# A change to a kernel

A Trainium2 kernel in raw Bass. Each change is traced through the code before it is run; then its result is given, and at the end why.

## The inputs

From the reference program:

~~~python
kernel_name = 'mk_prb_d1_jaxref_r4_92c536'
~~~

The reference program's inputs, by name, type and shape:

~~~text
L0_attn_x: float32 [4, 1024, 256]
L0_attn_W_qkv: float32 [256, 768]
L0_attn_b_qkv: float32 [768]
L0_attn_W_out: float32 [256, 256]
L0_attn_b_out: float32 [256]
L0_ffn_w_gate: float32 [16, 256]
L0_ffn_w1_e: float32 [16, 128, 256]
L0_ffn_w3_e: float32 [16, 128, 256]
L0_ffn_w2_e: float32 [16, 256, 128]
L0_ffn_w1_s: float32 [256, 256]
L0_ffn_w3_s: float32 [256, 256]
L0_ffn_w2_s: float32 [256, 256]
~~~

## The kernel

This version passes the check below. Parts that the changes do not touch are left out, as marked.

~~~python
from contextlib import ExitStack
import numpy as np
import concourse.bass as bass
from concourse import mybir
F32 = mybir.dt.float32
BF16 = mybir.dt.bfloat16
I32, U32 = mybir.dt.int32, mybir.dt.uint32
ALU = mybir.AluOpType
ACT = mybir.ActivationFunctionType
AX = mybir.AxisListType
P = 128
B, T, C = 4, 1024, 256
N = B * T
H, D = 16, 16
NT = N // P
TPB = T // P
CC = C // P
E, F = 16, 128
NS = 2
G, TOPG, TOPK = 4, 2, 4
NX = N * TOPK // P + E
EPS = 1e-5
ROPE_BASE = 10000.0
HG = 4
NG = B * H // HG
GR = HG * D
QH = T // 2
VW = D + 1
Q_PART = [0, 0, 0, 1, 1, 2]
K_PART = [0, 1, 2, 0, 1, 0]
TERMS = len(Q_PART)
KR = TERMS * D
MR = 3
SCALE = D ** -0.5
def need(eng, sem, n):
    if isinstance(n, int) and n <= 0:
        return
    eng.wait_ge(sem, n)
def wait_alone(eng, sem, n, passed):
    eng.wait_ge(sem, n)
    eng.sem_inc(passed, 1)
class Chain:
    def __init__(self, eng, sem, passed=None):
        self.eng, self.sem, self.passed, self.base, self.n = eng, sem, passed, 0, 0
    def link(self, ins):
        self.n += 1
        ins.then_inc(self.sem, 1)
        self.follow(self.passed)
    def link_alone(self, ins, passed):
        self.n += 1
        ins.then_inc(self.sem, 1)
        self.follow(passed)
    def follow(self, passed):
        if passed is None:
            self.eng.wait_ge(self.sem, self.base + self.n)
        else:
            wait_alone(self.eng, self.sem, self.base + self.n, passed)
def rounds(eng, n, emit):
    emit(0)
    with eng.Fori(1, n) as j:
        emit(j)
def steps(eng, n, per, total, work):
    deepest = max(lag for lag, _ in work)
    def round_(j, count=per):
        for s in range(count):
            for lag, part in work:
                k = j * per + s - lag
                if isinstance(k, int) and not 0 <= k < total:
                    continue
                part(k, (s - lag) % per, j + (s - lag) // per)
    round_(0)
# ... lines 72 to 78 stand in the diff
        ps = lambda n, s: ctx.enter_context(nc.psum_tensor(n, s, F32))
        sem = lambda n: ctx.enter_context(nc.semaphore(n))
        xs = sb("xs", [P, NT, C])
        wsb = sb("wsb", [P, CC, W])
        brow = sb("brow", [1, W])
        brest = sb("brest", [1, W])
        bparts = [sb(f"bpart{n}", [1, W], BF16) for n in range(3)]
        bias3 = sb("bias3", [3, W], BF16)
# ... lines 87 to 94 stand in the diff
        std = sb("std", [P, NT])
        rstd = sb("rstd", [P, NT])
        nwt = sb("nwt", [P, NT])
# ... lines 98 to 105 left out
        vst = sb("vst", [P, 2, H, VW])
        lg = sb("lg", [P, NT, E])
        gb = {n: sb("g_" + n, sh) for n, sh in dict(
            ex=[P, TPB, E], sc=[P, TPB, E], hi=[P, TPB * G, 2], lo=[P, TPB * G, 2], m1=[P, TPB * G],
# ... lines 110 to 123 stand in the diff
        xn_ok, xT_ok, xt_ok = sem("xn_ok"), sem("xT_ok"), sem("xt_ok")
        qk_ok, qks_ok, vg_ok, vs_ok = sem("qk_ok"), sem("qks_ok"), sem("vg_ok"), sem("vs_ok")
        rc_ok, rs_ok, qr_ok, qrT_ok = sem("rc_ok"), sem("rs_ok"), sem("qr_ok"), sem("qrT_ok")
        p1_ok, r1_ok, p2_ok, p3_ok = sem("p1_ok"), sem("r1_ok"), sem("p2_ok"), sem("p3_ok")
        st_out = [sem(f"st_out{i}") for i in range(2)]
# ... lines 129 to 135 stand in the diff
        TURN, PROJ, ROT, BACK, SPLIT = 1, 2, 3, 5, 6
        @block.sync
        def _(sp):
            sp.dma_start(brow[:, 0:3 * C], b_qkv.rearrange("(a c) -> a c", a=1)).then_inc(b_in, 16)
            sp.dma_start(xs[:, 0:TPB, :], x_tiles[0]).then_inc(x_in[0], 16)
            sp.dma_start(wsb[:], w_qkvg.rearrange("(c p) n -> p c n", p=P)).then_inc(w_in, 16)
            for b in range(1, B):
                sp.dma_start(xs[:, b * TPB:(b + 1) * TPB, :], x_tiles[b]).then_inc(x_in[b], 16)
            sp.dma_start(ropesb[:], rope.rearrange("(n p) a d -> p n a d", p=P)).then_inc(c_in, 16)
            sp.wait_ge(bp_ok, 3)
            for n in range(3):
                sp.dma_start(bias3[n:n + 1, :], bparts[n][:]).then_inc(b3_in, 16)
            def store_xn(k, t, b):
                sp.wait_ge(xn_ok, k + 1)
                sp.dma_start(s_xn[bass.ds(k * P, P), :], xn[:, t % 2, :]).then_inc(xn_out[t % 2], 16)
            def store_v(k, t, b):
# ... lines 152 to 157 stand in the diff
                sp.wait_ge(p3_ok, k + 1)
                sp.wait_ge(p2_ok, k + 1)
                for part in range(3):
                    for blk in range(4):
                        heads = slice((blk % 2) * H // 2, (blk % 2 + 1) * H // 2)
                        if blk < 2:
                            dst = s_q[hh, bass.ds(b, 1), part, :, heads, :]
                        else:
                            dst = s_k[bass.ds(b, 1), part, :, heads, hh * QH:(hh + 1) * QH]
                        sp.dma_start(dst.rearrange("b d h t -> (b h) d t"), stg[:, hh, part, blk, :])\
# ... lines 168 to 175 stand in the diff
            own = Chain(pool, pool_own)
            own.link(nc.gpsimd.memset(ident[:], 0.0))
            nc.gpsimd.affine_select(out=ident[:], in_=ident[:], compare_op=ALU.not_equal, fill=1.0, base=0,
# ... lines 179 to 188 stand in the diff
                pool.wait_ge(qks_ok, k + 1)
                need(pool, qr_ok, k - 1)
                src = qks[:, sl, :].rearrange("p (h d) -> p h d", d=D)
                dst = rs[:, sl, :].rearrange("p (h d) -> p h d", d=D)
                sn = ropesb[:, t, 1:2, :]
                hd = D // 2
                nc.gpsimd.tensor_tensor(dst[:, :, 0:hd], src[:, :, hd:D],
                                        sn[:, :, 0:hd].to_broadcast([P, 2 * H, hd]), ALU.mult)
                nc.gpsimd.tensor_tensor(dst[:, :, hd:D], src[:, :, 0:hd],
                                        sn[:, :, hd:D].to_broadcast([P, 2 * H, hd]), ALU.mult).then_inc(rs_ok, 1)
                nc.gpsimd.tensor_tensor(rc[:, sl, :].rearrange("p (h d) -> p h d", d=D), src,
                                        ropesb[:, t, 0:1, :].to_broadcast([P, 2 * H, D]), ALU.mult).then_inc(rc_ok, 1)
# ... lines 201 to 205 left out
            steps(pool, B, TPB, NT, [(PROJ, sines), (SPLIT, part3)])
        @block.vector
        def _(dve):
# ... lines 209 to 211 left out
            dve.wait_ge(bp_ok, 1)
# ... lines 213 to 215 left out
            dve.wait_ge(bp_ok, 2)
            dve.wait_ge(brest_ok, 1)
            v.tensor_tensor(bparts[2][:], brest[:], bparts[1][:], ALU.subtract).then_inc(bp_ok, 1)
# ... lines 219 to 265 left out
            def normalise(k, t, b):
# ... lines 267 to 269 left out
                v.tensor_scalar(xn[:, t % 2, :], pick(xs[:, bass.ds(k, 1), :]),
                                pick(mv[:, bass.ds(k, 1), 0:1]), rstd[:, bass.ds(k, 1)],
# ... lines 272 to 284 left out
            def routing(k, t, b):
                if t == 2:
                    own.base, own.n = setup + ROOT_LINKS + b * ROUTE_LINKS, 0
                for piece in {2: (0, 1), 3: (2,), 4: (3,), 5: (4, 5), 6: (6,), 7: (7,)}.get(t, ()):
                    route(nc, dve, own, gb, keep, b, piece, ex_ok, ex_used, sel_ok, passed_dve)
                assert t != TPB - 1 or own.n == ROUTE_LINKS, own.n
            steps(dve, B, TPB, NT, [(0, normalise), (0, other_stats), (BACK, rest), (ROT, rotate), (TPB, routing)])
# ... lines 292 to 298 stand in the diff
            act.wait_ge(b0_ok, 1)
            nc.scalar.activation(bparts[0][:], brow[:], ACT.Copy).then_inc(bp_ok, 1)
            act.wait_ge(brest_ok, 1)
            nc.scalar.activation(bparts[1][:], brest[:], ACT.Copy).then_inc(bp_ok, 1)
            act.wait_ge(ones_ok, 2)
            act.wait_ge(var_ok, 1)
            nc.scalar.activation(std[:, 0:TPB], var[:, 0:TPB], ACT.Sqrt).then_inc(std_ok, 1)
            def root(k, t, b):
                if isinstance(k, int) and t == 6:
                    act.wait_ge(var_ok, 2)
                    nc.scalar.activation(std[:, TPB:NT], var[:, TPB:NT], ACT.Sqrt).then_inc(std_ok, 1)
            def turn(k, t, b):
                act.wait_ge(xT_ok, k + 1)
                need(act, vg_ok, k - 1)
                nc.scalar.activation(xt[:, t % 2, :, :], pT[t % 2][:, 0:C].rearrange("p (c n) -> p c n", c=CC),
                                     ACT.Copy).then_inc(xt_ok, 1)
            def take(k, t, b):
                act.wait_ge(qk_ok, k + 1)
                need(act, qr_ok, k - 1)
                nc.scalar.activation(qks[:, t % 2, :], pQ[t % 2][:, :], ACT.Copy).then_inc(qks_ok, 1)
                act.wait_ge(vg_ok, k + 1)
                need(act, v_out[t % 2], (b * TPB // 2 + t // 2) * 16)
                nc.scalar.activation(vst[:, t % 2, :, 0:D],
                                     pV[t % 2][:, 0:C].rearrange("p (h d) -> p h d", d=D), ACT.Copy)\
                    .then_inc(vs_ok, 1)
                nc.scalar.activation(lg[:, bass.ds(k, 1), :], pV[t % 2][:, C:C + E].unsqueeze(1), ACT.Copy)\
                    .then_inc(lg_ok, 1)
                if t == TPB - 1:
                    act.wait_ge(lg_ok, k + 1)
                    need(act, ex_used, b)
                    nc.scalar.activation(gb["ex"][:], lg[:, bass.ds(b * TPB, TPB), :], ACT.Exp, scale=-1.0)\
                        .then_inc(ex_ok, 1)
            def part1(k, t, b):
                act.wait_ge(qrT_ok, k + 1)
                if t % 4 == 0:
                    need(act, st_out[t // 4], b * 12 * 16)
                c0 = (t % 4) * P
                nc.scalar.activation(stg[:, t // 4, 0, :, c0:c0 + P],
                                     pR[t % 2][:, :].rearrange("p (k n) -> p k n", k=4), ACT.Copy)\
                    .then_inc(p1_ok, 1)
            def part2(k, t, b):
                act.wait_ge(r1_ok, k + 1)
# ... lines 341 to 349 stand in the diff
            pe.wait_ge(ones_ok, 1)
            pe.wait_ge(w_in, 16)
            pe.wait_ge(b3_in, 48)
            def turn(k, t, b):
                pe.wait_ge(xn_ok, k + 1)
                need(pe, xt_ok, k - 1)
                for c in range(CC):
                    mm = pe.transpose(pT[t % 2][:, c * P:(c + 1) * P], xn[:, t % 2, c * P:(c + 1) * P], ident[:])
                mm.then_inc(xT_ok, 1)
            def project(k, t, b):
                pe.wait_ge(xt_ok, k + 1)
                need(pe, qks_ok, k - 1)
                pe.matmul(pQ[t % 2][:, :], ones3[:], bias3[:, 0:2 * C], start=True, stop=False)
                for c in range(CC):
                    mm = pe.matmul(pQ[t % 2][:, :], xt[:, t % 2, c, :], wsb[:, c, 0:2 * C],
                                   start=False, stop=(c == CC - 1))
                mm.then_inc(qk_ok, 1)
                need(pe, lg_ok, k - 1)
                pe.matmul(pV[t % 2][:, 0:C + E], ones3[:], bias3[:, 2 * C:W], start=True, stop=False)
                for c in range(CC):
                    mm = pe.matmul(pV[t % 2][:, 0:C + E], xt[:, t % 2, c, :], wsb[:, c, 2 * C:W],
                                   start=False, stop=(c == CC - 1))
                mm.then_inc(vg_ok, 1)
            def back(k, t, b):
                pe.wait_ge(qr_ok, k + 1)
                need(pe, r1_ok, k - 1)
                for blk in range(4):
                    mm = pe.transpose(pR[t % 2][:, blk * P:(blk + 1) * P], qr[:, t % 2, blk * P:(blk + 1) * P],
# ... lines 378 to 395 stand in the diff
    v = nc.vector
    tt = lambda o, x, y, op: own.link(v.tensor_tensor(o, x, y, op))
    bc = lambda a, shape: a.to_broadcast(shape)
    hi, lo, gs = gb["hi"], gb["lo"], gb["gs"]
    rows = bass.ds(b * TPB, TPB)
# ... lines 401 to 436 left out
        own.link(v.tensor_reduce(gb["cnt"][:], gb["a"][:, :, PAD:], AX.X, ALU.add))
        own.link(v.tensor_scalar(gb["cnt"][:], gb["cnt"][:], -1.0, float(TOPK), ALU.mult, ALU.add))
    if piece == 5:
# ... lines 440 to 443 left out
        v.tensor_copy(keep["sel"][:, rows, :], gb["a"][:, :, PAD:]).then_inc(sel_ok, 1)
# ... lines 445 to 460 left out
    for sh, src, dst in ((1, name, "c"), (2, "c", "ex2"), (4, "ex2", "c"), (8, "c", "ms")):
# ... lines 462 to 464 left out
KC = T // P
# ... lines 466 to 473 left out
def plan_counters(nc, own, plan, s_idx, zero_out, counters_ok):
    g = nc.gpsimd
    own.link(g.memset(plan["zero"][:], 0.0))
    g.dma_start(s_idx.rearrange("(p n) a -> p (n a)", p=P), plan["zero"][:]).then_inc(zero_out, 16)
# ... lines 478 to 480 left out
    own.link(g.tensor_copy(plan["tile"][:], plan["itile"][:]))
    g.tensor_scalar(plan["filled"][:], plan["tile"][:, 0:NT], float(P), 0.0, ALU.mult, ALU.add)        .then_inc(counters_ok, 1)
def plan_counts(nc, own, plan, keep, counters_ok, nt_ok):
    full = [P, E, NT]
    own.eng.wait_ge(counters_ok, 1)
    own.link(nc.vector.tensor_tensor(plan["full"][:], keep["tot"][:].unsqueeze(2).to_broadcast(full),
                                     plan["filled"][:].unsqueeze(1).to_broadcast(full), ALU.is_gt))
    nc.vector.tensor_reduce(plan["nt"][:], plan["full"][:], AX.X, ALU.add).then_inc(nt_ok, 1)
def plan_offsets(nc, own, plan, nt_ok, sums_ok):
    g = nc.gpsimd
    wait_alone(own.eng, nt_ok, 1, own.passed)
    for sh, src, dst in ((1, "nt", "c0"), (2, "c0", "c1"), (4, "c1", "c0"), (8, "c0", "c1")):
        own.link(g.tensor_copy(plan[dst][:, 0:sh], plan[src][:, 0:sh]))
        own.link(g.tensor_tensor(plan[dst][:, sh:E], plan[src][:, sh:E], plan[src][:, 0:E - sh], ALU.add))
    own.link(g.tensor_tensor(plan["off"][:], plan["c1"][:], plan["nt"][:], ALU.subtract))
    own.link(g.tensor_scalar(plan["off"][:], plan["off"][:], float(P), 0.0, ALU.mult, ALU.add))
    own.eng.sem_inc(sums_ok, 1)
def plan_places(nc, own, plan, keep):
    g = nc.gpsimd
    shape = [P, NT, TOPK, E]
    own.link(g.tensor_tensor(plan["pos"][:], keep["pre"][:], plan["off"][:].unsqueeze(1).to_broadcast([P, NT, E]),
                             ALU.add))
    own.link(g.tensor_tensor(plan["prod"][:], keep["mk"][:], plan["pos"][:].unsqueeze(2).to_broadcast(shape),
                             ALU.mult))
    halve(nc, own, plan["prod"][:], E)
    own.link(g.tensor_copy(keep["where"][:].rearrange("p (n k) -> p n k", k=TOPK), plan["prod"][:, :, :, 0]))
def plan_tiles(nc, own, plan, keep, sums_ok):
    shape = [1, NX, E]
    own.eng.wait_ge(sums_ok, 1)
    own.link(nc.vector.tensor_tensor(plan["le"][:], plan["c1"][0:1, :].unsqueeze(1).to_broadcast(shape),
                                     plan["tile"][0:1, :].unsqueeze(2).to_broadcast(shape), ALU.is_le))
    own.link(nc.vector.tensor_reduce(plan["eidf"][:], plan["le"][:], AX.X, ALU.add))
# ... lines 513 to 525 stand in the diff
        mp = sb("mp", [P, 2, 3, 16], BF16)
        mrow = sb("mrow", [48, 2, P], BF16)
        osb = sb("osb", [P, QH])
        rec = sb("rec", [P, 16])
        on = sb("on", [P, 2, 4, HG, D])
        identb = sb("identb", [P, P], BF16)
        ident = sb("ident_b", [P, P])
        pm = [ctx.enter_context(nc.psum_tensor(f"pm{i}", [P, 2, 512], F32)) for i in range(2)]
# ... lines 534 to 541 stand in the diff
        mrow_in = [sem(f"mrow_in{i}") for i in range(2)]
        osb_ok, rec_ok = sem("osb_ok"), sem("rec_ok")
        o_out = [sem(f"o_out{i}") for i in range(2)]
        pool_own, passed = sem("pool_own_b"), sem("passed_b")
        plan = {n: sb("p_" + n, sh, d) for n, sh, d in (
# ... lines 547 to 551 left out
        counters_ok, nt_ok, sums_ok, plan_dve = sem("counters_ok"), sem("nt_ok"), sem("sums_ok"), sem("plan_dve")
        plan_out = [sem(f"plan_out{i}") for i in range(2)]
        block = ctx.enter_context(nc.Block())
# ... lines 555 to 558 left out
        FIRST = AHEAD + 1
        FIRST_ROWS = 18
        before = [sum(len(uses(i)) for i in range(k)) for k in range(QUADS + 1)]
        PER = before[QUADS]
        def place(g, k, i):
            return FIRST + g * PER + before[k] + i
# ... lines 565 to 585 stand in the diff
            def store(use, half, j, gg):
                sp.wait_ge(mx_free, use + 1)
# ... lines 588 to 595 stand in the diff
                    g = j * 2 + gg
                    need(sp, st_ok, g * 64)
                    load(1 - gg, (g + 1) % NG)
                    need(sp, pv_ok, g * QUADS)
                    if gg == 0:
                        load_v(1, j, 1)
                    else:
                        load_v(0, (j + 1) % (NG // 2), 0)
                    if gg == 1:
                        store(place(g, 2, 2), 1, j, 0)
                    elif not (isinstance(j, int) and j == 0):
                        store(place(g, 2, 2), 1, j - 1, 1)
                    rows(place(g, ROWS1, 2), 1, gg)
                    store(place(g, 10, 2), 0, j, gg)
                    rows(place(g, ROWS0, 2), 0, 1 - gg)
                    if isinstance(g, int) and g == 1:
                        weights()
            def weights():
                w_in = keep["w_in"]
                sp.dma_start(keep["w13"][:], w13.rearrange("(c p) e n -> p c e n", p=P)).then_inc(w_in, 16)
                sp.dma_start(keep["w2"][:], w2).then_inc(w_in, 16)
                sp.dma_start(keep["w_out"][:], w_out.rearrange("(c p) n -> p c n", p=P)).then_inc(w_in, 16)
                sp.dma_start(keep["b_out"][:], b_out.rearrange("(a c) -> a c", a=1).to_broadcast([P, C]))\
# ... lines 619 to 625 left out
        def _(pool):
            own = Chain(pool, pool_own, passed)
            own.link(nc.gpsimd.memset(ident[:], 0.0))
            nc.gpsimd.affine_select(out=ident[:], in_=ident[:], compare_op=ALU.not_equal, fill=1.0, base=0,
                                    pattern=[[-1, P]], channel_multiplier=1).then_inc(id_ok, 1)
# ... lines 631 to 636 stand in the diff
            def split(n, half, last_use):
                own.base, own.n = start + n * 4, 0
                wait_alone(pool, mx_free, last_use + 1, passed)
# ... lines 640 to 644 left out
            def send(n, sl, uses):
                if not (isinstance(uses, int) and uses == 0):
                    wait_alone(pool, plan_out[sl], 64 * uses, passed)
                nc.gpsimd.tensor_copy(plan["slot"][:, sl, :], keep["where"][:, bass.ds(n * TOPK, TOPK)])\
                    .then_inc(slot_ok, 1)
                nc.gpsimd.tensor_copy(plan["data"][:, sl:sl + 1], plan["tok"][:, bass.ds(n, 1)]).then_inc(slot_ok, 1)
                wait_alone(pool, slot_ok, 2 * (n + 1), passed)
                for k in range(TOPK):
                    pool.indirect_dma_start(
                        out=s_idx, out_offset=bass.IndirectOffsetOnAxis(ap=plan["slot"][:, sl, k:k + 1], axis=0),
                        in_=plan["data"][:, sl:sl + 1], in_offset=None).then_inc(plan_out[sl], 16)
            split(0, 0, 15)
            plan_offsets(nc, planned, plan, nt_ok, sums_ok)
            def body(j):
                for gg in range(2):
                    g = j * 2 + gg
                    for half in (1, 0):
                        i = gg * 2 + 1 - half
                        split(2 * g + 2 - half, half, place(g, SWITCH - 1 if half else SWITCH + 7, 1))
# ... lines 664 to 669 stand in the diff
                        else:
                            for n in (2 * i - 4, 2 * i - 3):
                                send(n, n % 2, n // 2)
            rounds(pool, NG // 2, body)
            for i in range(2):
                wait_alone(pool, plan_out[i], 64 * NT // 2, passed)
        @block.scalar
        def _(act):
            def body(j):
                for gg in range(2):
                    g = j * 2 + gg
                    for k in range(QUADS):
                        q = g * QUADS + k
                        need(act, pv_ok, q - 1)
                        for i in range(4):
                            act.wait_ge(st_ok, q * 4 + i + 1)
                            nc.scalar.activation(pr[:, (k % 2) * 4 + i, :], pst[i % 2][:, :], ACT.Exp, scale=SCALE)\
                                .then_inc(exp_ok, 1)
                            if k % 8 == 1 and i == 1:
                                u = 2 * g + k // 8 - 1
                                if not (isinstance(u, int) and u < 0):
                                    take_o(u, (k // 8 + 1) % 2)
# ... lines 692 to 706 stand in the diff
                                        AX.X, ALU.max).then_inc(mx_free, 1)
            def maxrows(use, slot, half, sent):
                dve.wait_ge(mx_full, use + 1)
                need(dve, mrow_in[half], 16 * sent)
                nc.vector.tensor_copy(mrow[:, half, :], pm[slot][0:48, 0, 0:P]).then_inc(mx_free, 1)
            def normalise(use, slot, half, u, outs):
                dve.wait_ge(mx_full, use + 1)
                o = pm[slot][:, 0, :].rearrange("p (m w) -> p m w", w=32)
                nc.vector.reciprocal(rec[:].unsqueeze(2), o[:, :, D:VW]).then_inc(rec_ok, 1)
                dve.wait_ge(rec_ok, u + 1)
                need(dve, o_out[half], outs * 16)
# ... lines 718 to 726 stand in the diff
                    maximum(use, use % 2, n // 16, n % 16)
            def body(j):
                for gg in range(2):
                    g = j * 2 + gg
                    for k in range(QUADS):
                        if k in (SWITCH, SWITCH + 8):
                            need(dve, mp_ok, 2 * g + 1 + k // 8)
                        if isinstance(j, int) and gg == 0 and k == 9:
                            plan_tiles(nc, planned, plan, keep, sums_ok)
                        for i, what in enumerate(uses(k)):
                            use = place(g, k, i)
                            slot = (FIRST + before[k] + i) % 2
                            if what == "out":
                                u = 2 * g + k // 8 - 1
                                half = (k // 8 + 1) % 2
                                if isinstance(u, int) and u < 0:
                                    dve.wait_ge(mx_full, use + 1)
                                    nc.vector.memset(rec[:], 1.0).then_inc(mx_free, 1)
                                    continue
                                normalise(use, slot, half, u, g - (1 if half else 0))
                            elif what == "rows":
                                half = 1 if k == ROWS1 else 0
                                maxrows(use, slot, half, g if half else g + 1)
                            else:
                                maximum(use, slot, what // 16, what % 16)
# ... lines 752 to 754 left out
        def _(pe):
            def scores_max(buf, task, slot, use):
                for kk in range(2):
                    max_half(buf, task, slot, use, kk)
            def max_half(buf, task, slot, use, kk):
                half, h, qi = task // 16, task % 16 // 4, task % 4
                if kk == 0:
                    need(pe, mx_free, use - 1)
                mm = pe.matmul(pm[slot][:, kk, :], qt[buf][0:KR, half, h, qi * P:(qi + 1) * P],
                               kt[buf][0:KR, h, kk * 512:(kk + 1) * 512], start=True, stop=True)
                if kk == 1:
                    mm.then_inc(mx_full, 1)
            def turn_rows(slot, use, half, n):
                need(pe, mx_free, use - 1)
# ... lines 769 to 771 left out
            def turn_out(slot, use, u):
                need(pe, mx_free, use - 1)
                pe.wait_ge(osb_ok, u + 1)
                for n in range(4):
                    mm = pe.transpose(pm[slot][:, 0, n * P:(n + 1) * P], osb[:, n * P:(n + 1) * P], ident[:])
                mm.then_inc(mx_full, 1)
            def scores(buf, half, kc, h, s):
                need(pe, exp_ok, s - 1)
                pe.matmul(pst[h % 2][:, :], kt[buf][0:KR + MR, h, kc * P:(kc + 1) * P],
                          qt[buf][0:KR + MR, half, h, :], start=True, stop=True)\
                    .then_inc(st_ok, 1)
            def pv(buf, k, q, u):
# ... lines 784 to 786 left out
                for h in range(HG):
                    mm = pe.matmul(po[k // 8][32 * h:32 * h + VW, :], vt[buf][:, k % 8, h * VW:(h + 1) * VW],
                                   pr[:, (k % 2) * 4 + h, :], start=(k % 8 == 0), stop=(k % 8 == 7),
# ... lines 790 to 803 stand in the diff
                    for k in range(QUADS):
                        q = g * QUADS + k
                        half, kc = k // 8, k % 8
                        if k == 0:
                            pe.wait_ge(mrow_in[0], 16 * (g + 1))
                            pe.wait_ge(v_in[gg], 16 * (j + 1))
# ... lines 810 to 815 stand in the diff
                        slots = [(FIRST + before[k] + i) % 2 for i in range(len(us))]
                        scores(gg, half, kc, 0, 4 * q)
                        scores(gg, half, kc, 1, 4 * q + 1)
# ... lines 819 to 821 left out
                        scores(gg, half, kc, 2, 4 * q + 2)
                        max_half(mbuf, us[1], slots[1], place(g, k, 1), 1)
                        scores(gg, half, kc, 3, 4 * q + 3)
                        if not (isinstance(q, int) and q == 0):
                            pb, pk = (gg, k - 1) if k else (1 - gg, QUADS - 1)
                            pv(pb, pk, q - 1, 2 * g + pk // 8 if k else 2 * g - 1)
                        if len(us) == 3:
                            if us[2] == "out":
                                u = 2 * g + k // 8 - 1
                                if isinstance(u, int) and u < 0:
# ... lines 832 to 841 left out
            end = FIRST + NG * PER
            turn_out(end % 2, end, 2 * NG - 1)
def stage_c(nc, s_xn, s_idx, s_y, keep):
    PER, HALF = 8, 4
    with ExitStack() as ctx:
        sb = lambda n, s, d=F32: ctx.enter_context(nc.sbuf_tensor(n, s, d))
        sem = lambda n: ctx.enter_context(nc.semaphore(n))
        w13, w2, eid = keep["w13"], keep["w2"], keep["eid"]
# ... lines 850 to 859 left out
        pT, pG, pH, pY = ([ctx.enter_context(nc.psum_tensor(f"c_{n}{i}", [P, 512], F32)) for i in range(2)]
                          for n in ("pT", "pG", "pH", "pY"))
        id_ok, idf_in, idT_ok, idx_ok, slot_ok = (sem("c_" + n) for n in ("id_ok", "idf_in", "idT_ok", "idx_ok", "slot_ok"))
# ... lines 863 to 866 left out
        pool_own, passed = sem("pool_own_c"), sem("passed_c")
# ... lines 868 to 870 left out
        def _(sp):
            sp.dma_start(idf[:], s_idx.rearrange("(q a p) o -> a q (p o)", q=2, p=P)).then_inc(idf_in, 16)
            def store(k, t, j):
                sp.wait_ge(ys_ok, k + 1)
                sp.dma_start(s_y[bass.ds(k * P, P), :], ys[:, t % 4, :]).then_inc(y_out[t % 4], 16)
# ... lines 876 to 879 left out
        def _(pool):
            own = Chain(pool, pool_own)
            own.link(nc.gpsimd.memset(ident[:], 0.0))
            nc.gpsimd.affine_select(out=ident[:], in_=ident[:], compare_op=ALU.not_equal, fill=1.0, base=0,
                                    pattern=[[-1, P]], channel_multiplier=1).then_inc(id_ok, 1)
            pool.wait_ge(idx_ok, 1)
            def gather(k, t, j):
                half = t // HALF
                if t % HALF == 0:
                    if not isinstance(j, int):
                        for i in range(HALF):
                            wait_alone(pool, g_in[t + i], 16 * j, passed)
                    nc.gpsimd.tensor_copy(slot[:, half, :], idx[:, bass.ds(k, HALF)]).then_inc(slot_ok, 1)
                    wait_alone(pool, slot_ok, 2 * j + half + 1, passed)
                if not isinstance(j, int):
                    wait_alone(pool, xT_ok, k - PER + 1, passed)
# ... lines 896 to 901 left out
        def _(act):
            def turned(k, t, j):
                act.wait_ge(xT_ok, k + 1)
                need(act, gu_ok, k - 1)
                nc.scalar.activation(xt[:, t % 2, :, :], pT[t % 2][:, 0:C].rearrange("p (c n) -> p c n", c=CC),
                                     ACT.Copy).then_inc(xt_ok, 1)
# ... lines 908 to 933 left out
        def _(pe):
            pe.wait_ge(id_ok, 1)
# ... lines 936 to 947 left out
            def turn(k, t, j):
                pe.wait_ge(g_in[t], 16 * (j + 1))
                need(pe, xt_ok, k - 1)
                for c in range(CC):
                    mm = pe.transpose(pT[t % 2][:, c * P:(c + 1) * P], xg[:, t, c * P:(c + 1) * P], ident[:])
                mm.then_inc(xT_ok, 1)
            def up(k, t, j):
                pe.wait_ge(xt_ok, k + 1)
                need(pe, hb_ok, k - 1)
                for c in range(CC):
                    mm = pe.matmul(pG[t % 2][:, 0:2 * F], xt[:, t % 2, c, :],
                                   w13[:, c, chosen(t), :].rearrange("p a n -> p (a n)"),
                                   start=(c == 0), stop=(c == CC - 1))
                mm.then_inc(gu_ok, 1)
# ... lines 962 to 972 left out
def stage_d(nc, x, s_xn, s_o, s_y, out, keep):
    PER, BUF = 8, 8
    used = lambda t, j, n: j * PER // n + t // n
    with ExitStack() as ctx:
        sb = lambda n, s, d=F32: ctx.enter_context(nc.sbuf_tensor(n, s, d))
        sem = lambda n: ctx.enter_context(nc.semaphore(n))
        w13, w2, wo, bo = keep["w13"], keep["w2"], keep["w_out"], keep["b_out"]
# ... lines 980 to 990 left out
        pT, pG, pH, pA = ([ctx.enter_context(nc.psum_tensor(f"d_{n}{i}", [P, 512], F32)) for i in range(2)]
# ... lines 992 to 995 left out
        id_ok, slot_ok, xT_ok, xt_ok, gu_ok, sg_ok, hb_ok, hT_ok, ht_ok, pa_ok, acc_ok, ys_ok = (
            sem("d_" + n) for n in ("id_ok", "slot_ok", "xT_ok", "xt_ok", "gu_ok", "sg_ok", "hb_ok", "hT_ok", "ht_ok",
                                    "pa_ok", "acc_ok", "ys_ok"))
        pool_own, dve_own, passed = sem("pool_own_d"), sem("dve_own_d"), sem("passed_d")
# ... lines 1000 to 1004 left out
        def _(sp):
            def load(k, t, j):
                need(sp, xT_ok, k - BUF + 1)
                need(sp, acc_ok, k - BUF + 1)
                rows = bass.ds(k * P, P)
                sp.dma_start(xr[:, t % BUF, :], xd[rows, :]).then_inc(in_ok[t % BUF], 16)
                sp.dma_start(xo[:, t % BUF, 0, :], s_xn[rows, :]).then_inc(in_ok[t % BUF], 16)
                sp.dma_start(xo[:, t % BUF, 1, :], s_o[rows, :]).then_inc(in_ok[t % BUF], 16)
            def store(k, t, j):
                sp.wait_ge(ys_ok, k + 1)
                sp.dma_start(od[bass.ds(k * P, P), :], ys[:, t % 2, :]).then_inc(y_out[t % 2], 16)
# ... lines 1016 to 1019 left out
        def _(pool):
            own = Chain(pool, pool_own)
            own.link(nc.gpsimd.memset(ident[:], 0.0))
            nc.gpsimd.affine_select(out=ident[:], in_=ident[:], compare_op=ALU.not_equal, fill=1.0, base=0,
                                    pattern=[[-1, P]], channel_multiplier=1).then_inc(id_ok, 1)
            def gather(k, t, j):
                if not (isinstance(k, int) and k < BUF):
                    wait_alone(pool, acc_ok, k - BUF + 1, passed)
                nc.gpsimd.tensor_copy(slot[:, t % BUF, :], keep["where"][:, bass.ds(k * TOPK, TOPK)]).then_inc(slot_ok, 1)
                wait_alone(pool, slot_ok, k + 1, passed)
# ... lines 1030 to 1084 left out
        def _(pe):
            pe.wait_ge(id_ok, 1)
            def turn(k, t, j):
                pe.wait_ge(in_ok[t % BUF], 48 * (used(t, j, BUF) + 1))
                need(pe, xt_ok, k - 1)
                for n in range(4):
                    mm = pe.transpose(pT[t % 2][:, n * P:(n + 1) * P], xo[:, t % BUF, n // 2, (n % 2) * P:(n % 2 + 1) * P],
                                      ident[:])
                mm.then_inc(xT_ok, 1)
            def up(k, t, j):
                pe.wait_ge(xt_ok, k + 1)
                need(pe, hb_ok, k - 1)
                for c in range(CC):
                    mm = pe.matmul(pG[t % 2][:, :], xot[:, t % BUF, c, :],
                                   w13[:, c, E:E + NS, :].rearrange("p s n -> p (s n)"),
                                   start=(c == 0), stop=(c == CC - 1))
                mm.then_inc(gu_ok, 1)
            def turn_h(k, t, j):
                pe.wait_ge(hb_ok, k + 1)
                need(pe, ht_ok, k - 1)
                for n in range(NS):
                    mm = pe.transpose(pH[t % 2][:, n * P:(n + 1) * P], hb[:, t % 2, n, :], ident[:])
                mm.then_inc(hT_ok, 1)
            def down(k, t, j):
# ... lines 1109 to 1112 left out
                for n in range(NS):
                    mm = pe.matmul(pA[t % 2][:, 0:C], ht[:, t % 2, n, :], w2[:, E + n, :], start=False,
                                   stop=(n == NS - 1))
                mm.then_inc(pa_ok, 1)
            steps(pe, NT // PER, PER, NT, [(0, turn), (DOWN, down), (HT, turn_h), (UP, up)])
def program(nc, x, w_qkvg, b_qkv, rope, w13, w2, w_out, b_out, out):
    s_q = nc.dram_tensor("s_q", [2, B, 3, D, H, QH], BF16).ap()
    s_k = nc.dram_tensor("s_k", [B, 3, D, H, T], BF16).ap()
    s_v = nc.dram_tensor("s_v", [N, H, VW], F32).ap()
    s_xn = nc.dram_tensor("s_xn", [N, C], F32).ap()
    s_o = nc.dram_tensor("s_o", [N, C], F32).ap()
    s_idx = nc.dram_tensor("s_idx", [NX * P, 1], F32).ap()
    s_y = nc.dram_tensor("s_y", [NX * P, C], F32).ap()
    with ExitStack() as ctx:
        sb = lambda n, shape, d=F32: ctx.enter_context(nc.sbuf_tensor(n, shape, d))
        keep = dict(
            sel=sb("sel", [P, NT, E], BF16),
            mk=sb("mk", [P, NT, TOPK, E]),
# ... lines 1131 to 1144 stand in the diff
    inv = (1.0 / ROPE_BASE ** (np.arange(0, D, 2, dtype=np.float32) / np.float32(D))).astype(np.float32)
    angle = (np.arange(T, dtype=np.float32)[:, None] * inv[None, :]).astype(np.float64)
    cos, sin = np.cos(angle), np.sin(angle)
    return np.stack([np.concatenate([cos, cos], 1), np.concatenate([-sin, sin], 1)], 1).astype(np.float32)
def kernel(L0_attn_x, L0_attn_W_qkv, L0_attn_b_qkv, L0_attn_W_out, L0_attn_b_out, L0_ffn_w_gate, L0_ffn_w1_e,
# ... lines 1150 to 1154 left out
    arrays = {
        "x": a(L0_attn_x),
        "w_qkvg": a(np.concatenate([np.asarray(L0_attn_W_qkv), np.asarray(L0_ffn_w_gate).T], 1)),
        "b_qkv": a(L0_attn_b_qkv),
        "rope": rope_table(),
        "w13": a(np.concatenate([up(L0_ffn_w1_e, L0_ffn_w1_s), up(L0_ffn_w3_e, L0_ffn_w3_s)], 2)),
        "w2": a(np.concatenate([np.asarray(L0_ffn_w2_e).transpose(2, 0, 1),
                                np.asarray(L0_ffn_w2_s).reshape(C, NS, F).transpose(2, 1, 0)], 1)),
        "w_out": a(L0_attn_W_out),
        "b_out": a(L0_attn_b_out),
    }
    nc = bacc.Bacc("TRN2", target_bir_lowering=False, num_devices=1)
    aps = {n: nc.dram_tensor(n, v.shape, mybir.dt.from_np(v.dtype), kind="ExternalInput").ap()
           for n, v in arrays.items()}
    out = nc.dram_tensor("out", [B, T, C], F32, kind="ExternalOutput").ap()
    program(nc, **aps, out=out)
    return run_bass_kernel_spmd(nc, [arrays], core_ids=[0]).results[0]["out"]
~~~

## The check

Each version is built for the chip and then run in the instruction-level simulator with its race detector on. The run must end, and the outputs must be finite and agree with the reference within bounds. A version can fail by a data race, a semaphore race, a deadlock, NaN or inf, wrong values, a read of memory that it has not written, or a refusal by the build. The simulator fills memory that was never written with NaN and refuses most reads of bytes that still belong to an earlier tile.

## Change 1, to the kernel above

~~~diff
--- before.py
+++ after.py
@@ -72,7 +72,7 @@
     with eng.Fori(1, n) as j:
         round_(j)
     round_(n, deepest)
-def stage_a(nc, x, w_qkvg, b_qkv, rope, s_q, s_k, s_v, s_xn, keep):
+def stage_a(nc, x, w_qkvg, b_qkv, rope, s_q, s_k, s_v, s_xn, keep, first):
     W = 3 * C + E
     with ExitStack() as ctx:
         sb = lambda n, s, d=F32: ctx.enter_context(nc.sbuf_tensor(n, s, d))
@@ -87,8 +87,6 @@
         ones3 = sb("ones3", [3, P], BF16)
         ropesb = sb("ropesb", [P, TPB, 2, D])
         ident = sb("ident_a", [P, P])
-        ones = sb("ones_a", [P, P], BF16)
-        below = sb("below", [P, P], BF16)
         bnst = sb("bnst", [P, NT, 6])
         mv = sb("mv", [P, NT, 2])
         var = sb("var", [P, NT])
@@ -110,14 +108,13 @@
             m2=[P, TPB * G], gs=[P, TPB, G], gt=[P, TPB, G, G], ge=[P, TPB, G, G], lt4=[P, G, G],
             rank=[P, TPB, G], ok=[P, TPB, G], ms=[P, TPB, E], top=[P, TPB, 8], a=[P, TPB, PAD + E], bq=[P, TPB, PAD + E],
             c=[P, TPB, PAD + E], ex2=[P, TPB, PAD + E], cnt=[P, TPB], ws=[P, TPB], kth=[P, TOPK], mw=[P, TPB, TOPK, E]).items()}
-        cnt = sb("cnt", [P, E], BF16)
         pT = [ps(f"pT{i}", [P, 512]) for i in range(2)]
         pQ = [ps(f"pQ{i}", [P, 512]) for i in range(2)]
         pV = [ps(f"pV{i}", [P, 512]) for i in range(2)]
         pR = [ps(f"pR{i}", [P, 512]) for i in range(2)]
         x_in = [sem(f"x_in{b}") for b in range(B)]
         w_in, c_in, b_in, b3_in = sem("w_in"), sem("c_in"), sem("b_in"), sem("b3_in")
-        id_ok, ones_ok, bp_ok, mats_ok = sem("id_ok"), sem("ones_ok"), sem("bp_ok"), sem("mats_ok")
+        id_ok, ones_ok, bp_ok = sem("id_ok"), sem("ones_ok"), sem("bp_ok")
         b0_ok, brest_ok, stats_ok = sem("b0_ok"), sem("brest_ok"), sem("stats_ok")
         dve_own, pool_own = sem("dve_own_a"), sem("pool_own_a")
         var_ok, std_ok = sem("var_ok"), sem("std_ok")
@@ -129,7 +126,7 @@
         v_out = [sem(f"v_out{i}") for i in range(2)]
         xn_out = [sem(f"xn_out{i}") for i in range(2)]
         lg_ok, ex_ok, ex_used = sem("lg_ok"), sem("ex_ok"), sem("ex_used")
-        sel_ok, cnt_ok, pre_ok, keep_ok = sem("sel_ok"), sem("cnt_ok"), sem("pre_ok"), sem("keep_ok")
+        sel_ok, mats_ok = sem("sel_ok"), sem("mats_ok")
         passed, passed_dve = sem("passed_a"), sem("passed_dve_a")
         block = ctx.enter_context(nc.Block())
         x_tiles = x.rearrange("b (n p) c -> b p n c", p=P)
@@ -152,6 +149,10 @@
                 sp.wait_ge(vs_ok, k + 1)
                 sp.dma_start(s_v[bass.ds(k * P, P), :, :], vst[:, t % 2, :, :]).then_inc(v_out[t % 2], 16)
             def store_parts(k, t, b):
+                if isinstance(k, int) and k == NT - SPLIT + 1:
+                    for i in range(2):
+                        sp.wait_ge(st_out[i], 12 * 16 * (B - 1))
+                    load_operands(sp, s_q, s_k, first["qt"], first["kt"], 0, first["qk_in"])
                 if t % 4 != 3:
                     return
                 hh = t // 4
@@ -168,8 +169,10 @@
                             .then_inc(st_out[hh], 16)
             steps(sp, B, TPB, NT, [(0, store_xn), (PROJ, store_v), (SPLIT, store_parts)])
             for i in range(2):
+                sp.wait_ge(v_out[i], 16 * NT // 2)
+            load_values(sp, s_v, first["vt"], 0, 0, first["v_in"])
+            for i in range(2):
                 sp.wait_ge(st_out[i], 12 * 16 * B)
-                sp.wait_ge(v_out[i], 16 * NT // 2)
                 sp.wait_ge(xn_out[i], 16 * NT // 2)
         @block.gpsimd
         def _(pool):
@@ -179,10 +182,14 @@
                                     pattern=[[-1, P]], channel_multiplier=1).then_inc(id_ok, 1)
             nc.gpsimd.memset(ones3[:], 1.0).then_inc(ones_ok, 1)
             nc.gpsimd.memset(vst[:], 1.0).then_inc(ones_ok, 1)
-            nc.gpsimd.memset(ones[:], 1.0).then_inc(mats_ok, 1)
+            nc.gpsimd.memset(keep["ones"][:], 1.0).then_inc(mats_ok, 1)
+            below = keep["below"]
             own.link(nc.gpsimd.memset(below[:], 1.0))
             nc.gpsimd.affine_select(out=below[:], in_=below[:], compare_op=ALU.is_gt, fill=0.0, base=0,
                                     pattern=[[1, P]], channel_multiplier=-1).then_inc(mats_ok, 1)
+            pool.wait_ge(mats_ok, 2)
+            nc.gpsimd.memset(first["kt"][KR:KR + MR, :, :], 1.0).then_inc(mats_ok, 1)
+            pool.wait_ge(mats_ok, 3)
             pool.wait_ge(c_in, 16)
             def sines(k, t, b):
                 sl = t % 2
@@ -292,7 +299,7 @@
             own.base, own.n = setup + ROOT_LINKS + B * ROUTE_LINKS, 0
             dve.wait_ge(sel_ok, B)
             own.link(v.tensor_reduce(keep["cntf"][:], keep["sel"][:].rearrange("p n e -> p e n"), AX.X, ALU.add))
-            v.tensor_copy(cnt[:], keep["cntf"][:]).then_inc(cnt_ok, 1)
+            v.tensor_copy(keep["cnt"][:], keep["cntf"][:])
         @block.scalar
         def _(act):
             act.wait_ge(b_in, 16)
@@ -341,9 +348,6 @@
                 c0 = (t % 4) * P
                 nc.scalar.activation(stg[:, t // 4, 1, :, c0:c0 + P], r1[:, t % 2, :, :], ACT.Copy).then_inc(p2_ok, 1)
             steps(act, B, TPB, NT, [(0, root), (BACK, part1), (TURN, turn), (SPLIT, part2), (PROJ, take)])
-            act.wait_ge(pre_ok, 2)
-            nc.scalar.activation(keep["pre"][:].rearrange("p n e -> p (n e)"), pQ[0][:, :], ACT.Copy)
-            nc.scalar.activation(keep["tot"][:], pQ[1][:, 0:E], ACT.Copy).then_inc(keep_ok, 1)
         @block.tensor
         def _(pe):
             pe.wait_ge(id_ok, 1)
@@ -378,18 +382,6 @@
                                       ident[:])
                 mm.then_inc(qrT_ok, 1)
             steps(pe, B, TPB, NT, [(BACK, back), (TURN, turn), (PROJ, project)])
-            pe.wait_ge(mats_ok, 2)
-            pe.wait_ge(sel_ok, B)
-            pe.wait_ge(qks_ok, NT)
-            sel, pre = keep["sel"], pQ[0][:, :].rearrange("p (n e) -> p n e", e=E)
-            pe.matmul(pre, below[:], sel[:], start=True, stop=True)
-            for n in range(NT - 1):
-                rest_n = NT - 1 - n
-                mm = pe.matmul(pre[:, n + 1:NT, :], ones[:], sel[:, n:n + 1, :].to_broadcast([P, rest_n, E]),
-                               start=False, stop=True, skip_group_check=True)
-            mm.then_inc(pre_ok, 1)
-            pe.wait_ge(cnt_ok, 1)
-            pe.matmul(pQ[1][:, 0:E], ones[:], cnt[:], start=True, stop=True).then_inc(pre_ok, 1)
 ROOT_LINKS, ROUTE_LINKS = 5, 42
 PAD = 8
 def route(nc, dve, own, gb, keep, b, piece, ex_ok, ex_used, sel_ok, passed):
@@ -513,13 +505,27 @@
     own.link(nc.vector.tensor_scalar(keep["eid"][:], plan["eidf"][:], float(E - 1), None, ALU.min))
 Q_RUNS = [(0, 1, 3), (1, 1, 2), (2, 1, 1)]
 K_RUNS = [(0, 3, 1), (0, 2, 1), (0, 1, 1)]
-def stage_b(nc, s_q, s_k, s_v, s_o, s_idx, w13, w2, w_out, b_out, keep):
+def load_operands(eng, s_q, s_k, qt, kt, gi, done):
+    for src, dst, runs in ((s_q[0], qt[:, 0, :, :], Q_RUNS), (s_q[1], qt[:, 1, :, :], Q_RUNS), (s_k, kt, K_RUNS)):
+        row = 0
+        for part, count, rep in runs:
+            heads = bass.ds(gi % 4 * HG, HG)
+            parts = src[bass.ds(gi // 4, 1), part:part + count, :, heads, :].rearrange("b a d h t -> (b a) d (h t)")
+            if rep > 1:
+                parts = parts.to_broadcast([rep, D, parts.shape[2]])
+            end = row + count * rep * D
+            eng.dma_start(dst[row:end], parts).then_inc(done, 16)
+            row = end
+def load_values(eng, s_v, vt, j, gg, done):
+    eng.dma_start(vt[:, :, :], s_v[bass.ds((j // 2) * T, T), bass.ds((j % 2) * 2 * HG + gg * HG, HG), :]
+                  .rearrange("(n p) h w -> p n (h w)", p=P)).then_inc(done, 16)
+def stage_b(nc, s_q, s_k, s_v, s_o, s_idx, w13, w2, w_out, b_out, keep, first):
     with ExitStack() as ctx:
         sb = lambda n, s, d=F32: ctx.enter_context(nc.sbuf_tensor(n, s, d))
         sem = lambda n: ctx.enter_context(nc.semaphore(n))
-        qt = [sb(f"qt{i}", [P, 2, HG, QH], BF16) for i in range(2)]
-        kt = [sb(f"kt{i}", [P, HG, T], BF16) for i in range(2)]
-        vt = [sb(f"vt{i}", [P, KC, HG * VW]) for i in range(2)]
+        qt = [first["qt"], sb("qt1", [P, 2, HG, QH], BF16)]
+        kt = [first["kt"], sb("kt1", [P, HG, T], BF16)]
+        vt = [first["vt"], sb("vt1", [P, KC, HG * VW])]
         pr = sb("pr", [P, 8, QH])
         mx = sb("mx", [P, 2, 16])
         mrest = sb("mrest", [P, 16])
@@ -534,8 +540,9 @@
         pst = [ctx.enter_context(nc.psum_tensor(f"pst{i}", [P, 512], F32)) for i in range(2)]
         po = [ctx.enter_context(nc.psum_tensor(f"po{i}", [P, 512], F32)) for i in range(2)]
         id_ok, row1_ok, po_ok = sem("idb_ok"), sem("row1_ok"), sem("po_ok")
-        qk_in = [sem(f"qk_in{i}") for i in range(2)]
-        v_in = [sem(f"v_in{i}") for i in range(2)]
+        qk_in = [first["qk_in"], sem("qk_in1")]
+        v_in = [first["v_in"], sem("v_in1")]
+        pre_ok, keep_ok = sem("pre_ok"), sem("keep_ok")
         st_ok, exp_ok, pv_ok = sem("st_ok"), sem("exp_ok"), sem("pv_ok")
         mx_full, mx_free = sem("mx_full"), sem("mx_free")
         mp_ok = sem("mp_ok")
@@ -565,21 +572,9 @@
         @block.sync
         def _(sp):
             def load(buf, gi):
-                for src, dst, runs in ((s_q[0], qt[buf][:, 0, :, :], Q_RUNS), (s_q[1], qt[buf][:, 1, :, :], Q_RUNS),
-                                       (s_k, kt[buf], K_RUNS)):
-                    row = 0
-                    for part, count, rep in runs:
-                        parts = src[bass.ds(gi // 4, 1), part:part + count, :, bass.ds(gi % 4 * HG, HG), :]\
-                            .rearrange("b a d h t -> (b a) d (h t)")
-                        if rep > 1:
-                            parts = parts.to_broadcast([rep, D, parts.shape[2]])
-                        end = row + count * rep * D
-                        sp.dma_start(dst[row:end], parts).then_inc(qk_in[buf], 16)
-                        row = end
+                load_operands(sp, s_q, s_k, qt[buf], kt[buf], gi, qk_in[buf])
             def load_v(buf, j, gg):
-                sp.dma_start(vt[buf][:, :, :],
-                             s_v[bass.ds((j // 2) * T, T), bass.ds((j % 2) * 2 * HG + gg * HG, HG), :]
-                             .rearrange("(n p) h w -> p n (h w)", p=P)).then_inc(v_in[buf], 16)
+                load_values(sp, s_v, vt[buf], j, gg, v_in[buf])
             def rows(use, half, buf):
                 sp.wait_ge(mx_free, use + 1)
                 sp.dma_start(qt[buf][KR:KR + MR, half, :, :], mrow[:, half, :]).then_inc(mrow_in[half], 16)
@@ -588,8 +583,6 @@
                 dst = s_o[bass.ds((j // 2) * T + half * QH, QH), bass.ds((j % 2) * 2 * GR + gg * GR, GR)]
                 sp.dma_start(dst.rearrange("(n p) c -> p n c", p=P),
                              on[:, half, :, :, :].rearrange("p n h d -> p n (h d)")).then_inc(o_out[half], 16)
-            load(0, 0)
-            load_v(0, 0, 0)
             rows(FIRST_ROWS, 0, 0)
             def body(j):
                 for gg in range(2):
@@ -631,6 +624,9 @@
             own.link(nc.gpsimd.memset(identb[:], 0.0))
             nc.gpsimd.affine_select(out=identb[:], in_=identb[:], compare_op=ALU.not_equal, fill=1.0, base=0,
                                     pattern=[[-1, P]], channel_multiplier=1).then_inc(id_ok, 1)
+            wait_alone(pool, id_ok, 2, passed)
+            nc.gpsimd.memset(kt[1][KR:KR + MR, :, :], 1.0).then_inc(row1_ok, 1)
+            wait_alone(pool, row1_ok, 1, passed)
             start = own.n
             planned = Chain(pool, plan_own, passed)
             plan_counters(nc, planned, plan, s_idx, zero_out, counters_ok)
@@ -664,6 +660,7 @@
                         if not isinstance(j, int):
                             send(4 * j + i, i % 2, 2 * j + i // 2)
                         elif i == 0:
+                            wait_alone(pool, keep_ok, 2, passed)
                             plan_places(nc, planned, plan, keep)
                         elif i == 1:
                             wait_alone(pool, zero_out, 16, passed)
@@ -692,15 +689,17 @@
             def take_o(u, half):
                 act.wait_ge(pv_ok, 8 * (u + 1))
                 nc.scalar.activation(osb[:, :], po[half][:, :], ACT.Copy).then_inc(osb_ok, 1)
+            act.wait_ge(pre_ok, 1)
+            nc.scalar.activation(keep["tot"][:], pst[1][:, 0:E], ACT.Copy).then_inc(keep_ok, 1)
+            act.wait_ge(pre_ok, 2)
+            nc.scalar.activation(keep["pre"][:].rearrange("p n e -> p (n e)"), po[1][:, :], ACT.Copy)\
+                .then_inc(keep_ok, 1)
             act.wait_ge(po_ok, 1)
             rounds(act, NG // 2, body)
             take_o(2 * NG - 1, 1)
         @block.vector
         def _(dve):
-            for i in range(2):
-                nc.vector.memset(kt[i][KR:KR + MR, :, :], 1.0).then_inc(row1_ok, 1)
-            nc.vector.memset(po[0][:, :], 0.0)
-            nc.vector.memset(po[1][:, :], 0.0).then_inc(po_ok, 1)
+            nc.vector.memset(po[0][:, :], 0.0).then_inc(po_ok, 1)
             def maximum(use, slot, half, col):
                 dve.wait_ge(mx_full, use + 1)
                 nc.vector.tensor_reduce(mx[:, half, col:col + 1], pm[slot][:, :, :].rearrange("p a n -> p (a n)"),
@@ -718,9 +717,11 @@
                 nc.vector.tensor_tensor(on[:, half, :, :, :].rearrange("p n h d -> p (n h) d"), o[:, :, 0:D],
                                         rec[:].unsqueeze(2).to_broadcast([P, 16, D]), ALU.mult).then_inc(mx_free, 1)
             planned = Chain(dve, plan_dve)
-            plan_counts(nc, planned, plan, keep, counters_ok, nt_ok)
             for use in range(FIRST):
                 n = use - (use > FIRST_ROWS)
+                if use == FIRST_ROWS - 3:
+                    dve.wait_ge(keep_ok, 1)
+                    plan_counts(nc, planned, plan, keep, counters_ok, nt_ok)
                 if use == FIRST_ROWS:
                     maxrows(use, use % 2, 0, 0)
                 else:
@@ -790,14 +791,27 @@
                                    tile_position=(0, 32 * h))
                 mm.then_inc(pv_ok, 1)
             pe.wait_ge(id_ok, 2)
-            pe.wait_ge(row1_ok, 2)
             pe.wait_ge(qk_in[0], LOAD)
+            sel, pre = keep["sel"], po[1][:, :].rearrange("p (n e) -> p n e", e=E)
+            def count_ahead(n):
+                if n < 0:
+                    pe.matmul(pst[1][:, 0:E], keep["ones"][:], keep["cnt"][:], start=True, stop=True).then_inc(pre_ok, 1)
+                    pe.matmul(pre, keep["below"][:], sel[:], start=True, stop=True)
+                elif n < NT - 1:
+                    mm = pe.matmul(pre[:, n + 1:NT, :], keep["ones"][:],
+                                   sel[:, n:n + 1, :].to_broadcast([P, NT - 1 - n, E]),
+                                   start=False, stop=True, skip_group_check=True)
+                    if n == NT - 2:
+                        mm.then_inc(pre_ok, 1)
             for use in range(FIRST):
+                for n in range(2 * use - 1, 2 * use + 1):
+                    count_ahead(n)
                 if use == FIRST_ROWS:
                     turn_rows(use % 2, use, 0, 0)
                 else:
                     scores_max(0, use - (use > FIRST_ROWS), use % 2, use)
             pe.wait_ge(po_ok, 1)
+            pe.wait_ge(keep_ok, 2)
             def body(j):
                 for gg in range(2):
                     g = j * 2 + gg
@@ -810,6 +824,8 @@
                         if k == 8:
                             pe.wait_ge(mrow_in[1], 16 * (g + 1))
                         if k == SWITCH:
+                            if isinstance(g, int) and g == 0:
+                                pe.wait_ge(row1_ok, 1)
                             pe.wait_ge(qk_in[1 - gg], LOAD * (j + 1 + gg))
                         mbuf = gg if k < SWITCH else 1 - gg
                         us = uses(k)
@@ -1131,14 +1147,18 @@
             wk=sb("wk", [P, NT, TOPK]),
             pre=sb("pre", [P, NT, E]),
             tot=sb("tot", [P, E]),
-            cntf=sb("cntf", [P, E]),
+            cntf=sb("cntf", [P, E]), cnt=sb("cnt", [P, E], BF16),
+            ones=sb("ones", [P, P], BF16), below=sb("below", [P, P], BF16),
             where=sb("where", [P, NT * TOPK], U32),
             eid=sb("eid", [1, NX], I32),
             w13=sb("w13s", [P, CC, E + NS, 2 * F]), w2=sb("w2s", [P, E + NS, C]),
             w_out=sb("wos", [P, CC, C]), b_out=sb("bos", [P, C]),
             w_in=ctx.enter_context(nc.semaphore("w_in_c")))
-        stage_a(nc, x, w_qkvg, b_qkv, rope, s_q, s_k, s_v, s_xn, keep)
-        stage_b(nc, s_q, s_k, s_v, s_o, s_idx, w13, w2, w_out, b_out, keep)
+        first = dict(
+            qt=sb("qt0", [P, 2, HG, QH], BF16), kt=sb("kt0", [P, HG, T], BF16), vt=sb("vt0", [P, KC, HG * VW]),
+            qk_in=ctx.enter_context(nc.semaphore("qk_in0")), v_in=ctx.enter_context(nc.semaphore("v_in0")))
+        stage_a(nc, x, w_qkvg, b_qkv, rope, s_q, s_k, s_v, s_xn, keep, first)
+        stage_b(nc, s_q, s_k, s_v, s_o, s_idx, w13, w2, w_out, b_out, keep, first)
         stage_c(nc, s_xn, s_idx, s_y, keep)
         stage_d(nc, x, s_xn, s_o, s_y, out, keep)
 def rope_table():
~~~

### Trace

1. The hunks, in order.
- `stage_a` takes `first`; `ones`, `below`, `cnt` move into `keep`; `cnt_ok`, `pre_ok`, `keep_ok` leave stage A.
- `store_parts` loads group 0 into `first["qt"]`, `first["kt"]` on `qk_in0` at `k == NT - SPLIT + 1`; the SP tail loads `first["vt"]` on `v_in0`.
- Pool in A sets `first["kt"][96:99]` to 1, counted on `mats_ok`.
- DVE's `cnt` copy loses its increment; ACT's copies and PE's prefix matmuls leave A.
- `load_operands`, `load_values` are factored out; buffer 0 and its semaphores come from `first`; `load(0, 0)`, `load_v(0, 0, 0)` are dropped.
- Pool in B sets `kt[1][96:99]` on `row1_ok` and waits `keep_ok >= 2` before `plan_places`.
- ACT in B copies `pst[1]` to `tot` and `po[1]` to `pre`.
- DVE drops the `kt` memsets and the `po[1]` memset; `plan_counts` moves to `use == 15`.
- PE runs `count_ahead` into `pst[1]` and `po[1]`, waits `keep_ok >= 2`, and waits `row1_ok >= 1` at `SWITCH`.
- `program` allocates `first` for the whole kernel.

2. Early operand load. Does it fire, and after its data landed? `NT - SPLIT + 1` is 27. In the last round `round_(4, 8)`, k = 32 + s − 6 is an int, so s = 1 gives k = 27, t = 3, b = 3. In `round_(0)` k reaches only 1. Group 0 reads batch `gi // 4 = 0`. `st_out[i] >= 12*16*3 = 576` covers batches 0 to 2, and the wait stands before batch 3's stores of k = 27 are issued. Each semaphore then has exactly 576 outstanding or landed, so the wait means all landed. Batch 3's stores write `s_q[hh, 3]` and `s_k[3]`, disjoint from the reads. Destination rows: 48 + 32 + 16 = 96 = `KR`, so rows 0:96 stay clear of the memset on 96:99. Nine DMAs add 144 on `qk_in0`, as `load(0, 0)` did, and PE keeps `pe.wait_ge(qk_in[0], LOAD)`.

3. Value load. `v_out[i] >= 256` for both slots precedes `load_values`, so all of `s_v` has landed. PE waits `v_in[0] >= 16` at k = 0, j = 0. The counts on `v_in0` are unchanged.

4. Reads across the stages. `keep["cnt"]`, `ones`, `below`, `sel` and `first["kt"][96:99]` are written in A and read by PE in B with no semaphore of their own. The ordering is the `nc.Block()` boundary, which also carries `keep["tot"]` today; how the block end drains DVE's unincremented `cnt` copy is builder code that is not printed. `pool.wait_ge(mats_ok, 2)` then `3` are in-order counts of one engine.

5. Space. `first` adds per partition qt 2·4·512·2 = 8192, kt 4·1024·2 = 8192, vt 8·68·4 = 2176, total 18560 bytes to stages A, C and D. Several buffer lists are left out, so no total can be formed. In A the large items (`xs` 32 KiB, `w13s` 36 KiB, `w2s` 18 KiB, `stg` 24 KiB) come to 110 KiB, below the limit. The memset on GpSimd targets SBUF, start partition 96, which is legal for it.

6. `count_ahead` coverage. `range(2*use-1, 2*use+1)` gives n = −1, 0 at use 0; 15, 16 at use 8; 29, 30 at use 15; 31, 32 at use 16 do nothing. `FIRST_ROWS = 18` lies inside `range(FIRST)`, so FIRST ≥ 19 and n = 30 is reached. `pre_ok` becomes 1 after the `pst[1]` matmul, 2 after n = 30. `pre` spans 32·16 = 512 columns on 128 partitions; the `below` matmul with `start=True` writes the whole bank and sets every bit. The interleaved `scores_max` matmuls start only in `pm` banks, so the bits of `po[1]` stay set and the sums add.

7. Bank conflicts. ACT reads `pst[1]` after `pre_ok >= 1`; PE writes `pst[1]` next in `scores`, behind `keep_ok >= 2`. ACT reads `po[1]` after `pre_ok >= 2`, the last matmul there; the Trainium skill, "TensorE: Matmul & The Clock Gate", states that matmuls start and end in program order, so one increment covers all 32. `keep_ok` is raised by ACT's two copies: 1 is `tot`, 2 is `pre`. DVE's memset touches only `po[0]`.

8. Deadlock in the prologue? PE at use u needs `mx_free >= u − 1`. To reach n = 30 at use 15 it must pass use 14, needing `mx_free >= 13`. DVE stops at use 15 for `keep_ok >= 1`, which depends only on use 0's first matmul, and for `counters_ok`, which Pool raises in `plan_counters` before `split(0, 0, 15)`. Pool: `split` waits `mx_free >= 16`, i.e. DVE use 15, which follows `plan_counts`; `nt_ok` is therefore raised before `plan_offsets` waits. No cycle forms.

9. The removed `po[1]` memset. Who writes the bytes `take_o` reads? `pv` writes partitions 32h to 32h+16; `take_o` copies all 128 partitions into `osb`. Partitions 17 to 31 of each quadrant were zero before. Now the prefix matmuls write all 128 × 512 elements, so they hold finite counts, at most 4096, not NaN. `start=(k % 8 == 0)` overwrites the active partitions. `turn_out` transposes `osb`; `normalise` views the result as `w=32` and reads only `0:D` and `D:VW`. A transpose against identity with finite entries leaves other columns unaffected, and the count columns 17:32 are never read. The values stay right.

10. Ones rows. `kt[0][96:99]` comes from stage A. `kt[1][96:99]` is first needed by `scores` with buf 1 at g = 1, which reads `0:KR + MR`; `max_half` reads only `0:KR`. PE waits `row1_ok >= 1` at `k == SWITCH`, g = 0. Is `g` an int there? `rounds` calls `emit(0)` first, so j = 0, g = 0 is an int, and the wait precedes all of g = 1. SP's `load(1, 1)` writes rows 0:96 of `kt[1]` only, disjoint from the memset.

11. Pool counts. The new memset uses `row1_ok`, not `own`, so `start = own.n` is unchanged. `wait_alone(pool, id_ok, 2, passed)` is met by Pool's own two `affine_select` increments. `plan_places` reads `keep["pre"]` behind `keep_ok >= 2`. `plan_counts` reads `tot` behind `keep_ok >= 1`. `plan_tiles` at k = 9 follows on DVE and waits `sums_ok`.

12. Waits removed with the blocks. `sel_ok`, `qks_ok`, `cnt_ok`, `mats_ok` waits on PE in A guarded only the moved matmuls. `po_ok` had one increment and still has one, now on the `po[0]` memset; PE and ACT wait for 1. ACT's first read of `po[1]` in `take_o` follows `pv_ok`, and PE's `pv` into `po[1]` follows `keep_ok >= 2`.

13. Forecast. No printed line shows a race, a cycle or an unwritten read. The riskiest new access within a stage is PE overwriting `po[1]` and `pst[1]` after ACT's copies, closed by `pe.wait_ge(keep_ok, 2)`; the early load is closed by `sp.wait_ge(st_out[i], 12 * 16 * (B - 1))`. Open points are the block boundary for the unsignalled `cnt` copy, DMAs in flight across it, and SBUF totals. The version is expected to pass.

Verdict before the run: it passes the check (chance of passing: 72 in 100).

### Result

The version passed the check.

## Why change 1 passed

A near version failed with a data race:

~~~text
RaceCondition: Serialization hazard (Pool instruction with Q7 core 6 writing SBUF partitions 96-111 then Pool instruction with Q7 core 0 writing SBUF partitions 96-111): the earlier instruction is Pool instruction #12 and engine Pool is only synchronized with Pool instructions through #11 when the current instruction issues; two Q7 cores both reading, or both writing, the same 16 SBUF partitions at the same time can corrupt data and hang the Pool engine (seen on trn2 hardware). Make the Pool engine wait for the earlier instruction's completion before it issues the current one.
Earlier instruction:
[cut]
~~~

From that version to this one:

~~~diff
--- before.py
+++ after.py
@@ -188,5 +188,7 @@
             nc.gpsimd.affine_select(out=below[:], in_=below[:], compare_op=ALU.is_gt, fill=0.0, base=0,
                                     pattern=[[1, P]], channel_multiplier=-1).then_inc(mats_ok, 1)
+            pool.wait_ge(mats_ok, 2)
             nc.gpsimd.memset(first["kt"][KR:KR + MR, :, :], 1.0).then_inc(mats_ok, 1)
+            pool.wait_ge(mats_ok, 3)
             pool.wait_ge(c_in, 16)
             def sines(k, t, b):
@@ -623,5 +625,7 @@
             nc.gpsimd.affine_select(out=identb[:], in_=identb[:], compare_op=ALU.not_equal, fill=1.0, base=0,
                                     pattern=[[-1, P]], channel_multiplier=1).then_inc(id_ok, 1)
+            wait_alone(pool, id_ok, 2, passed)
             nc.gpsimd.memset(kt[1][KR:KR + MR, :, :], 1.0).then_inc(row1_ok, 1)
+            wait_alone(pool, row1_ok, 1, passed)
             start = own.n
             planned = Chain(pool, plan_own, passed)
~~~

The weak place was the two new GpSimd memsets on rows `KR:KR + MR`, partitions 96 to 98 (`KR` = 6·16 = 96). The message gives the rule. Q7 cores are counted from the operand's start partition, so this memset has core 0 writing partitions 96-111. A full 128-partition Pool write has core 6 writing the same partitions. Two cores writing the same 16 partitions at once is refused, even for different tensors.

In the near version the memset on `first["kt"]` followed the `affine_select` on `below`, and the one on `kt[1]` followed the `affine_select` on `identb`, with no wait. Both pairs fit the message's order, core 6 first and core 0 second. The message is cut before the names; the low instruction number, #12, points to the pair in stage A, which runs first.

Here `pool.wait_ge(mats_ok, 2)` and `wait_alone(pool, id_ok, 2, passed)` make Pool wait for the earlier write to complete. `pool.wait_ge(mats_ok, 3)` and `wait_alone(pool, row1_ok, 1, passed)` do the same before the next Pool instructions. Whether each of the four is needed alone is not run.

The Trainium skill, "GPSIMD Engine Reference", states that consecutive Pool instructions are no barrier between cores. The earlier kernel ran these memsets on VectorE, so no Q7 cores were involved.

On a chip. No chip run of this version is shown, and a pass in the simulator leaves that open.

The trace in hindsight. The trace never reached the deciding risk. Steps 4 and 11 quote three of the four Pool waits, omit `wait_alone(pool, row1_ok, 1, passed)`, and treat them as counts; step 5 checks only that partition 96 is legal. Step 13 therefore names the PSUM reuse as riskiest.

Step 7 says "all 32" matmuls: `count_ahead` issues 33 before that increment, 32 of them into `po[1]` (1 + 31), so the figure holds for that bank. Step 2 calls the last round `round_(4, 8)`, which is false: it is `round_(n, deepest)`, and the deepest lag in SP's list is `SPLIT` = 6, so it is `round_(4, 6)`. s = 1 still lies in that round, so k = 27 and the step's conclusion hold.

Steps 4, 5 and 8 rested on left-out lines. The pass settles the block boundary for `keep["cnt"]` and the early loads in the simulator, and it settles the SBUF total.

To carry over. When a write moves to GpSimd and its operand starts at a partition other than 0, work out which Q7 core writes those partitions in it and in the Pool instructions before and after. Check for a completion wait on each side, even when the tensors differ.
